# A change to a kernel

A Trainium2 kernel in raw Bass. Each change is traced through the code before it is run; then its result is given, and at the end why.

## The inputs

The reference program's inputs, by name, type and shape:

~~~text
x: float32 [4, 512, 512]
itok_BxS_13_99985: int32 [4, 512]
ctx_2048: float32 [4, 512, 512]
g_xattn: float32 [1]
g_ffn: float32 [1]
L0_ffn_W_base: float32 [512, 512]
L0_ffn_b_base: float32 [512]
L0_ffn_A_s: float32 [512, 16]
L0_ffn_B_s: float32 [16, 512]
L0_ffn_A_r: float32 [6, 512, 16]
L0_ffn_B_r: float32 [6, 16, 512]
L0_ffn_W_router: float32 [512, 6]
L0_ffn_b_router: float32 [6]
~~~

## The kernel

This version passes the check below. Parts that the changes do not touch are left out, as marked.

~~~python
from contextlib import ExitStack
import concourse.bass as bass
from concourse import mybir
ALU = mybir.AluOpType
ACT = mybir.ActivationFunctionType
AX = mybir.AxisListType
F32 = mybir.dt.float32
F32R = mybir.dt.float32r
F16 = mybir.dt.float16
I32 = mybir.dt.int32
P = 128
VOCAB = 25000
EPS = 1e-5
TOP_K = 2
EXTRA_AT = 12
def build_block(nc, x, ids, ct, gates, w_ffn, w_up, b_router, out):
    N, D = x.shape
    S = ct.shape[0]
    KC = D // P
    TILES = N // P
    EXTRAS = S - 1
    ITEMS = TILES + EXTRAS
    TPP = N // P
    PER_EXPERT = VOCAB // S
    E = b_router.shape[0]
    LORA = w_up.shape[0] - 1
    R = LORA // (E + 1)
    WN = w_ffn.shape[1]
    NA = (WN // 2 + 1) // 2 * 2
    NB = WN - NA
    BB = D - NA
    HR = BB + LORA
    assert NA <= 512 and NB <= 512 and LORA + 1 <= P and ITEMS == 19 and TILES == 16
    def tile_position(t):
        return t if t < EXTRA_AT else t + EXTRAS
    with ExitStack() as ctx:
        def sb(name, shape, dt=F32):
            return ctx.enter_context(nc.sbuf_tensor(name, shape, dt))
        def bank(name):
            return ctx.enter_context(nc.psum_tensor(name, [P, 512], F32))
        def sem(name):
            return ctx.enter_context(nc.semaphore(name))
        xg = sb("xg", [P, ITEMS * D])
        ct_split = sb("ct_split", [P, S * KC * 2 * D], F32R)
        ct_stage = sb("ct_stage", [P, 2, KC, D])
        w_stage = sb("w_stage", [P, KC, WN])
        w_split = sb("w_split", [P, KC, 2, WN], F32R)
        up_stage = sb("up_stage", [P, D])
        up_split = sb("up_split", [P, 2, D], F32R)
        h = sb("h", [P, D])
        hT = sb("hT", [P, 2, D], F32R)
        silu = sb("silu", [P, D])
        act = sb("act", [P, D])
        actT = sb("actT", [P, 2, D], F32R)
# ... lines 55 to 63 left out
        before = sb("before", [P, P], F16)
        ones = sb("ones", [P, P], F16)
        first_row = sb("first_row", [P, P], F16)
        iota_row = sb("iota_row", [P, P], F16)
# ... lines 68 to 79 left out
        slot_lo = sb("slot_lo", [P, TPP], I32)
# ... lines 81 to 85 left out
        lo_onehot = sb("lo_onehot", [P, TPP, P], F16)
# ... lines 87 to 97 left out
        gates_t = sb("gates_t", [P, 2])
        br = sb("br", [P, E])
# ... lines 100 to 110 left out
        z_ps, hT_ps, actT_ps, y_ps = bank("z_ps"), bank("hT_ps"), bank("actT_ps"), bank("y_ps")
        ffn_a = [bank("ffn_a0"), bank("ffn_a1")]
        ffn_b = [bank("ffn_b0"), bank("ffn_b1")]
        hwT_ps = actT_ps
        sort_ps, perm_ps, lead_ps = ffn_a[0], ffn_a[1], ffn_b[0]
        ids_loaded, gates_loaded, br_loaded = sem("ids_loaded"), sem("gates_loaded"), sem("br_loaded")
        ct_loaded = [sem(f"ct_loaded{s}") for s in range(S)]
        w_loaded, up_loaded = sem("w_loaded"), sem("up_loaded")
# ... lines 119 to 121 left out
        consts_ready = sem("consts_ready")
        pool_step = sem("pool_step")
        dve_step = sem("dve_step")
        gates_ready = sem("gates_ready")
        totals_ready, bases_done = sem("totals_ready"), sem("bases_done")
        perm_in_ready, perm_done = sem("perm_in_ready"), sem("perm_done")
        rows_ready, keys_ready, lead_done, tables_ready = (
            sem("rows_ready"), sem("keys_ready"), sem("lead_done"), sem("tables_ready"))
        ct_hi_ready, ct_lo_ready = sem("ct_hi_ready"), sem("ct_lo_ready")
        w_hi_ready, w_lo_ready = sem("w_hi_ready"), sem("w_lo_ready")
        stats_ready, rstd_ready, h_ready = sem("stats_ready"), sem("rstd_ready"), sem("h_ready")
        hT_done, hT_hi_ready, hT_lo_ready = sem("hT_done"), sem("hT_hi_ready"), sem("hT_lo_ready")
        z_done, silu_ready, act_ready = sem("z_done"), sem("silu_ready"), sem("act_ready")
# ... lines 135 to 139 left out
        ffn_done, max_ready, exp_ready = sem("ffn_done"), sem("max_ready"), sem("exp_ready")
        hw_ready, hwT_done, hwT_hi_ready, hwT_lo_ready = (
            sem("hw_ready"), sem("hwT_done"), sem("hwT_hi_ready"), sem("hwT_lo_ready"))
        up_done, out_ready = sem("up_done"), sem("out_ready")
        bn_ready, bn2_ready = sem("bn_ready"), sem("bn2_ready")
        router_step = sem("router_step")
        block = ctx.enter_context(nc.Block())
        CONSTS = 12
        def cols(tensor, position, width=D):
            return tensor[:, bass.ds(position * width, width)]
        @block.sync
        def _(sp):
            sp.dma_start(ids_sb[:], ids.rearrange("(p c) -> p c", c=TPP)).then_inc(ids_loaded, 16)
            sp.dma_start(gates_raw[:], gates.partition_broadcast(P)).then_inc(gates_loaded, 16)
            for s in range(S):
                if s >= 2:
                    sp.wait_ge(ct_hi_ready, s - 1)
                    sp.wait_ge(ct_lo_ready, s - 1)
                sp.dma_start(ct_stage[:, s % 2],
                             ct[s].rearrange("(k p) n -> p k n", p=P)).then_inc(ct_loaded[s], 16)
            sp.dma_start(w_stage[:], w_ffn.rearrange("(k p) n -> p k n", p=P)).then_inc(w_loaded, 16)
            sp.wait_ge(consts_ready, CONSTS)
            sp.dma_start(up_stage[0:LORA + 1, :], w_up).then_inc(up_loaded, 16)
            sp.dma_start(br[:], b_router.partition_broadcast(P)).then_inc(br_loaded, 16)
            for q in range(ITEMS):
                sp.wait_ge(x_landed[q], 16)
                sp.sem_inc(x_ready, 1)
            sp.wait_ge(out_stored, 16 * TILES)
        @block.gpsimd
        def _(pool):
            nc.gpsimd.memset(before[:], 1.0).then_inc(pool_step, 1)
            nc.gpsimd.memset(scan_keep[:], 1.0).then_inc(pool_step, 1)
            nc.gpsimd.iota(iota_row[:], [[1, P]], base=0, channel_multiplier=0,
                           allow_small_or_imprecise_dtypes=True).then_inc(consts_ready, 1)
            nc.gpsimd.iota(no_key[:, 0, :], [[1, TPP]], base=0, channel_multiplier=TPP,
                           allow_small_or_imprecise_dtypes=True).then_inc(consts_ready, 1)
            nc.gpsimd.iota(tile_starts[:], [[P, TILES - 1]], base=P, channel_multiplier=0,
                           allow_small_or_imprecise_dtypes=True).then_inc(consts_ready, 1)
# ... lines 178 to 187 left out
            nc.gpsimd.affine_select(out=before[:], in_=before[:], compare_op=ALU.is_gt, fill=0.0,
                                    base=0, pattern=[[1, P]], channel_multiplier=-1
                                    ).then_inc(consts_ready, 1)
            keep = scan_keep[:].rearrange("p (s c) -> p s c", c=TPP)
            nc.gpsimd.affine_select(out=keep, in_=keep, compare_op=ALU.is_gt, fill=0.0, base=0,
                                    pattern=[[0, S], [1, TPP]], channel_multiplier=0
                                    ).then_inc(consts_ready, 1)
            pool.wait_ge(pool_step, 4)
            nc.gpsimd.affine_select(out=ident[:], in_=ident[:], compare_op=ALU.not_equal, fill=1.0,
                                    base=0, pattern=[[-1, P]], channel_multiplier=1
                                    ).then_inc(consts_ready, 1)
            nc.gpsimd.affine_select(out=pair_least[:], in_=pair_least[:], compare_op=ALU.is_ge,
                                    fill=-1.5e-38, base=0, pattern=[[-1, E], [1, E]],
                                    channel_multiplier=0).then_inc(consts_ready, 1)
            nc.gpsimd.memset(up_stage[:], 0.0).then_inc(consts_ready, 1)
            nc.gpsimd.memset(minus_half[:], -0.5).then_inc(consts_ready, 1)
            pool.wait_ge(consts_ready, CONSTS)
            def root(n, done, step):
                nc.gpsimd.tensor_scalar(var_eps[:], stats[:, 1:2], EPS, 1.0, ALU.add, ALU.mult
                                        ).then_inc(pool_step, 1)
                pool.wait_ge(pool_step, step)
                nc.gpsimd.tensor_tensor(rstd[:], var_eps[:], minus_half[:], ALU.pow).then_inc(done, 1)
                pool.wait_ge(done, n + 1)
            AHEAD = 3
            pool.wait_ge(rows_ready, 1)
            for q in range(ITEMS + AHEAD):
                if q < ITEMS:
# ... lines 215 to 218 left out
                if n >= 0:
                    pool.wait_ge(stats_ready, n + 1)
                    root(n, rstd_ready, 4 + n + 1)
            LAG = 4
            for n in range(TILES + LAG):
                if n < TILES:
                    pool.wait_ge(stats2_ready, n + 1)
                    root(n, rstd2_ready, 4 + ITEMS + n + 1)
                t = n - LAG
                if t >= 0:
                    q = tile_position(t)
                    pool.wait_ge(out_ready, t + 1)
                    nc.gpsimd.indirect_dma_start(
                        out, bass.IndirectOffsetOnAxis(row_index[:, q:q + 1], 0), cols(xg, q), None
                    ).then_inc(out_stored, 16)
        @block.scalar
        def _(act_e):
            act_e.wait_ge(gates_loaded, 16)
            nc.scalar.activation(gates_t[:], gates_raw[:], ACT.Tanh).then_inc(gates_ready, 1)
            for s in range(S):
                act_e.wait_ge(ct_loaded[s], 16)
                dst = cols(ct_split, s, KC * 2 * D).rearrange("p (k h n) -> p k h n", k=KC, h=2)
                nc.scalar.activation(dst[:, :, 0, :], ct_stage[:, s % 2], ACT.Copy
                                     ).then_inc(ct_hi_ready, 1)
            act_e.wait_ge(w_loaded, 16)
            nc.scalar.activation(w_split[:, :, 0, :], w_stage[:], ACT.Copy).then_inc(w_hi_ready, 1)
            act_e.wait_ge(up_loaded, 16)
            nc.scalar.activation(up_split[:, 0], up_stage[:], ACT.Copy).then_inc(w_hi_ready, 1)
            def hT_hi(q):
                act_e.wait_ge(hT_done, q + 1)
                nc.scalar.activation(hT[:, 0], hT_ps[:], ACT.Copy).then_inc(hT_hi_ready, 1)
            def item(q, last=False):
                act_e.wait_ge(z_done, q + 1)
                nc.scalar.activation(silu[:], z_ps[:], ACT.Silu).then_inc(silu_ready, 1)
                if not last:
                    hT_hi(q + 1)
                act_e.wait_ge(actT_done, q + 1)
                nc.scalar.activation(actT[:, 0], actT_ps[:], ACT.Copy).then_inc(actT_hi_ready, 1)
            def h2T_hi(l, parity):
                act_e.wait_ge(h2T_done, l + 1)
                nc.scalar.activation(h2T[:, parity, 0], hT_ps[:], ACT.Copy).then_inc(h2T_hi_ready, 1)
            def expo(l):
                act_e.wait_ge(max_ready, l + 1)
                nc.scalar.activation(expd[:], logits[:], ACT.Exp, bias=neg_max[:],
                                     accum_out=exp_sum[:]).then_inc(exp_ready, 1)
            def hwT_hi(l):
                act_e.wait_ge(hwT_done, l + 1)
                nc.scalar.activation(hwT[:, 0], hwT_ps[:, 0:P], ACT.Copy).then_inc(hwT_hi_ready, 1)
            hT_hi(0)
            with act_e.Fori(0, ITEMS - 1) as q:
                item(q)
            q = ITEMS - 1
            act_e.wait_ge(z_done, q + 1)
            nc.scalar.activation(silu[:], z_ps[:], ACT.Silu).then_inc(silu_ready, 1)
            h2T_hi(0, 0)
            act_e.wait_ge(actT_done, q + 1)
            nc.scalar.activation(actT[:, 0], actT_ps[:], ACT.Copy).then_inc(actT_hi_ready, 1)
            h2T_hi(1, 1)
            def tile(l, parity):
                expo(l - 1)
                h2T_hi(l + 1, 1 - parity)
                hwT_hi(l - 1)
            with act_e.Fori(1, TILES - 2, 2) as l:
                tile(l, 1)
                tile(l + 1, 0)
            for l in (TILES - 1, TILES):
                expo(l - 1)
                hwT_hi(l - 1)
        @block.tensor
        def _(pe):
            pe.wait_ge(consts_ready, CONSTS)
            pe.wait_ge(totals_ready, 1)
            nc.tensor.matmul(sort_ps[:, 0:S], before[:], totals[:], start=True, stop=False)
            nc.tensor.matmul(sort_ps[:, 0:S], ones[:], totals_before[:], start=False, stop=True)
            nc.tensor.matmul(sort_ps[:, S:2 * S], ones[:], totals_before[:], start=True, stop=True
                             ).then_inc(bases_done, 1)
            pe.wait_ge(perm_in_ready, 1)
            for c in range(TPP):
                last = nc.tensor.matmul(perm_ps[:, 0:2 * ITEMS], lo_onehot[:, c, :],
                                        item_vals[:, c].rearrange("p a b -> p (a b)"),
                                        start=(c == 0), stop=(c == TPP - 1))
            last.then_inc(perm_done, 1)
            pe.wait_ge(keys_ready, 1)
            nc.tensor.matmul(lead_ps[:, 0:ITEMS], first_row[:], row_key[:], start=True, stop=True
                             ).then_inc(lead_done, 1)
            def split_product(ps, lhs, rhs, k, first, last, lhs_chunk=True):
                at = slice(k * P, (k + 1) * P)
                nc.tensor.matmul(ps, lhs[:, 0, at], rhs(0), start=first, stop=False)
                nc.tensor.matmul(ps, lhs[:, 0, at], rhs(1), start=False, stop=False)
                return nc.tensor.matmul(ps, lhs[:, 1, at], rhs(0), start=False, stop=last)
            def transpose_chunks(ps, src):
                for k in range(KC):
                    at = slice(k * P, (k + 1) * P)
                    last = nc.tensor.transpose(ps[:, at], src[:, at], ident[:])
                return last
            def expert_product(ps, lhs, key):
                for k in range(KC):
                    last = split_product(
                        ps[:], lhs,
                        lambda part: ct_split[:, bass.ds(((key * KC + k) * 2 + part) * D, D)],
                        k, k == 0, k == KC - 1)
                return last
            def key_of(q):
                return pe.value_load(key_table[0:1, bass.ds(q, 1)], min_val=0, max_val=S - 1)
            def transpose_h(q):
                pe.wait_ge(h_ready, q + 1)
                transpose_chunks(hT_ps, h).then_inc(hT_done, 1)
            def product_z(q):
                pe.wait_ge(hT_hi_ready, q + 1)
                pe.wait_ge(hT_lo_ready, q + 1)
                expert_product(z_ps, hT, key_of(q)).then_inc(z_done, 1)
            def product_y(q):
                pe.wait_ge(actT_hi_ready, q + 1)
                pe.wait_ge(actT_lo_ready, q + 1)
                expert_product(y_ps, actT, key_of(q)).then_inc(y_done, 1)
            def transpose_act(q):
                pe.wait_ge(act_ready, q + 1)
                transpose_chunks(actT_ps, act).then_inc(actT_done, 1)
            def transpose_h2(l):
                pe.wait_ge(h2_ready, l + 1)
                transpose_chunks(hT_ps, h).then_inc(h2T_done, 1)
            def ffn_chunks(l, parity, ks):
                lhs = h2T[:, parity]
                for k in ks:
                    split_product(ffn_a[parity][:, 0:NA], lhs,
                                  lambda part: w_split[:, k, part, 0:NA], k, k == 0, k == KC - 1)
                    last = split_product(ffn_b[parity][:, 0:NB], lhs,
                                         lambda part: w_split[:, k, part, NA:WN], k, k == 0, k == KC - 1)
                return last
            def ffn_begin(l, parity):
                pe.wait_ge(h2T_hi_ready, l + 1)
                pe.wait_ge(h2T_lo_ready, l + 1)
                ffn_chunks(l, parity, (0, 1))
            def transpose_hw(l):
                pe.wait_ge(hw_ready, l + 1)
                nc.tensor.transpose(hwT_ps[:, 0:P], hw[:], ident[:]).then_inc(hwT_done, 1)
            def product_up(l, parity):
                pe.wait_ge(hwT_hi_ready, l + 1)
                pe.wait_ge(hwT_lo_ready, l + 1)
                for ps, lo_col, hi_col in ((ffn_a[parity], 0, NA), (ffn_b[parity], NA, D)):
                    for left, right in ((0, 0), (0, 1), (1, 0)):
                        last = nc.tensor.matmul(ps[:, 0:hi_col - lo_col], hwT[:, left],
                                                up_split[:, right, lo_col:hi_col],
                                                start=False, stop=(left == 1), skip_group_check=True)
                last.then_inc(up_done, 1)
            transpose_h(0)
            pe.wait_ge(ct_hi_ready, S)
            pe.wait_ge(ct_lo_ready, S)
            pe.wait_ge(tables_ready, 1)
            product_z(0)
            transpose_h(1)
            transpose_act(0)
            product_z(1)
            transpose_h(2)
            product_y(0)
            transpose_act(1)
            with pe.Fori(2, ITEMS - 1) as q:
                product_z(q)
                transpose_h(q + 1)
                pe.wait_ge(x2_ready, q - 1)
                product_y(q - 1)
                transpose_act(q)
            product_z(ITEMS - 1)
            transpose_h2(0)
            pe.wait_ge(x2_ready, ITEMS - 2)
            product_y(ITEMS - 2)
            transpose_act(ITEMS - 1)
            pe.wait_ge(w_hi_ready, 2)
            pe.wait_ge(w_lo_ready, 2)
            ffn_begin(0, 0)
            transpose_h2(1)
            ffn_chunks(0, 0, (2, 3)).then_inc(ffn_done, 1)
            pe.wait_ge(x2_ready, ITEMS - 1)
            product_y(ITEMS - 1)
            def tile(l, parity, bank_used=True, ahead=True):
                if bank_used:
                    pe.wait_ge(out_ready, l - 1)
                ffn_begin(l, parity)
                if ahead:
                    transpose_h2(l + 1)
                ffn_chunks(l, parity, (2,))
                transpose_hw(l - 1)
                ffn_chunks(l, parity, (3,)).then_inc(ffn_done, 1)
                product_up(l - 1, 1 - parity)
            tile(1, 1, bank_used=False)
            with pe.Fori(2, TILES - 3, 2) as l:
                tile(l, 0)
# ... lines 406 to 411 left out
        def _(dve):
            steps = [0]
            def after(ins):
                steps[0] += 1
                ins.then_inc(dve_step, 1)
                dve.wait_ge(dve_step, steps[0])
# ... lines 418 to 425 left out
            after(nc.vector.memset(hw[:], 0.0))
            nc.vector.memset(hw[:, LORA:LORA + 1], 1.0)
            after(nc.vector.memset(first_row[0:1, :], 1.0))
            dve.wait_ge(ids_loaded, 16)
            for s in range(1, S):
                last = ts(at_least[:, s, :], ids_sb[:], float(PER_EXPERT * (S - s)), None, ALU.is_lt)
            after(last)
            after(tt(onehot[:], at_least[:, 0:S, :], at_least[:, 1:S + 1, :], ALU.subtract))
            dve.wait_ge(consts_ready, CONSTS)
            after(nc.vector.tensor_tensor_scan(
                rank[:].rearrange("p s c -> p (s c)"), scan_keep[:],
                onehot[:].rearrange("p s c -> p (s c)"), 0.0, ALU.mult, ALU.add))
            cp(totals[:], rank[:, :, TPP - 1])
            nc.vector.tensor_tensor_scan(
                totals_before[:, 1:S], scan_ones[:, 1:S], rank[:, 0:S - 1, TPP - 1], 0.0,
                ALU.mult, ALU.add).then_inc(totals_ready, 1)
            after(nc.vector.tensor_reduce(no_key[:, 1, :], at_least[:, 1:S, :].rearrange("p s c -> p c s"),
                                          axis=AX.X, op=ALU.add))
# ... lines 444 to 455 left out
            for a in range(2):
                tt(item_vals[:, :, a, :], in_item[:],
                   no_key[:, a, :].unsqueeze(2).to_broadcast([P, TPP, ITEMS]), ALU.mult)
            tt(lo_onehot[:], iota_row[:].unsqueeze(1).to_broadcast([P, TPP, P]),
               slot_lo[:].unsqueeze(2).to_broadcast([P, TPP, P]), ALU.is_equal).then_inc(perm_in_ready, 1)
            dve.wait_ge(perm_done, 1)
            cp(row_index[:], perm_ps[:, 0:ITEMS]).then_inc(rows_ready, 1)
            cp(row_key[:], perm_ps[:, ITEMS:2 * ITEMS]).then_inc(keys_ready, 1)
            after(ts(past_extras[:], item_tile[:], float(EXTRA_AT), float(EXTRAS), ALU.is_ge, ALU.mult))
            tt(target_table[:], item_tile[:], past_extras[:], ALU.add)
            dve.wait_ge(lead_done, 1)
            after(cp(item_key[:], lead_ps[:, 0:ITEMS]))
            extra = slice(EXTRA_AT, EXTRA_AT + EXTRAS)
            after(tt(starts_inside[:], item_key[:, extra], extra_key[:], ALU.not_equal))
            after(cp(item_key[:, extra], extra_key[:]))
            cp(key_table[:], item_key[:]).then_inc(tables_ready, 1)
            after(tt(gate_mask[:], row_key[:], item_key[:], ALU.is_equal))
            after(tt(gate_mask[:, extra], gate_mask[:, extra], starts_inside[:], ALU.mult))
            dve.wait_ge(gates_ready, 1)
            after(ts(gate_mask[:], gate_mask[:], gates_t[:, 0:1], None, ALU.mult))
            def item_stats(q):
                dve.wait_ge(x_ready, q + 1)
                nc.vector.bn_stats(bn[:], cols(xg, q)).then_inc(bn_ready, 1)
            def aggregate(done):
                nc.vector.bn_aggr(stats[:], bn[:]).then_inc(done, 1)
            def item_norm(q):
                dve.wait_ge(rstd_ready, q + 1)
                ts(h[:], cols(xg, q), stats[:, 0:1], rstd[:],
                   ALU.subtract, ALU.mult).then_inc(h_ready, 1)
            def hT_lo(q):
                dve.wait_ge(hT_hi_ready, q + 1)
                tt(hT[:, 1], hT_ps[:], hT[:, 0].bitcast(F32), ALU.subtract).then_inc(hT_lo_ready, 1)
            def activate(q, bn_sem=None, bn_count=0):
                if bn_sem is not None:
                    dve.wait_ge(bn_sem, bn_count)
                dve.wait_ge(silu_ready, q + 1)
                tt(act[:], z_ps[:], silu[:], ALU.mult).then_inc(act_ready, 1)
            def actT_lo(q):
                dve.wait_ge(actT_hi_ready, q + 1)
                tt(actT[:, 1], actT_ps[:], actT[:, 0].bitcast(F32), ALU.subtract).then_inc(actT_lo_ready, 1)
            def add_product(q, target):
                dve.wait_ge(y_done, q + 1)
                rows = cols(xg, target)
                nc.vector.scalar_tensor_tensor(rows, y_ps[:], gate_mask[:, bass.ds(q, 1)], rows,
                                               ALU.mult, ALU.add).then_inc(x2_ready, 1)
            def target_of(q):
                return dve.value_load(target_table[0:1, bass.ds(q, 1)], min_val=0, max_val=ITEMS - 1)
            def ct_lo(s):
                dve.wait_ge(ct_hi_ready, s + 1)
                dst = cols(ct_split, s, KC * 2 * D).rearrange("p (k h n) -> p k h n", k=KC, h=2)
                tt(dst[:, :, 1, :], ct_stage[:, s % 2], dst[:, :, 0, :].bitcast(F32), ALU.subtract
                   ).then_inc(ct_lo_ready, 1)
            ct_lo(0)
            ct_lo(1)
            item_stats(0)
            dve.wait_ge(bn_ready, 1)
            aggregate(stats_ready)
            ct_lo(2)
            item_norm(0)
            item_stats(1)
            dve.wait_ge(bn_ready, 2)
            aggregate(stats_ready)
            ct_lo(3)
            hT_lo(0)
            item_norm(1)
            dve.wait_ge(w_hi_ready, 2)
            tt(w_split[:, :, 1, :], w_stage[:], w_split[:, :, 0, :].bitcast(F32), ALU.subtract
               ).then_inc(w_lo_ready, 1)
            tt(up_split[:, 1], up_stage[:], up_split[:, 0].bitcast(F32), ALU.subtract
               ).then_inc(w_lo_ready, 1)
            def item(q, first=False):
                item_stats(q + 2)
                activate(q, bn_ready, q + 3)
                aggregate(stats_ready)
                hT_lo(q + 1)
                item_norm(q + 2)
                if not first:
                    add_product(q - 1, target_of(q - 1))
                actT_lo(q)
            item(0, first=True)
            with dve.Fori(1, EXTRA_AT + 1) as q:
                item(q)
            dve.wait_ge(x_ready, ITEMS)
            with dve.Fori(EXTRA_AT + 1, ITEMS - 2) as q:
                dve.wait_ge(x2_ready, q - 1)
                item(q)
            def tile_stats(p):
                nc.vector.bn_stats(bn[:], cols(xg, p)).then_inc(bn2_ready, 1)
            def tile_norm(l, p):
                dve.wait_ge(rstd2_ready, l + 1)
                ts(h[:], cols(xg, p), stats[:, 0:1], rstd[:],
                   ALU.subtract, ALU.mult).then_inc(h2_ready, 1)
            def h2T_lo(l, parity):
                dve.wait_ge(h2T_hi_ready, l + 1)
                tt(h2T[:, parity, 1], hT_ps[:], h2T[:, parity, 0].bitcast(F32), ALU.subtract
                   ).then_inc(h2T_lo_ready, 1)
            RSTEPS = 7
            def route(l, parity):
                ps = ffn_b[parity]
                n = [l * RSTEPS]
                def done(ins):
                    n[0] = n[0] + 1
                    ins.then_inc(router_step, 1)
                    dve.wait_ge(router_step, n[0])
                dve.wait_ge(ffn_done, l + 1)
                done(tt(logits[:], ps[:, HR:HR + E], br[:], ALU.add))
                nc.vector.tensor_reduce(neg_max[:], logits[:], axis=AX.X, op=ALU.max, negate=True
                                        ).then_inc(max_ready, 1)
                done(tt(pair_diff[:], logits[:].unsqueeze(1).to_broadcast([P, E, E]),
                        logits[:].unsqueeze(2).to_broadcast([P, E, E]), ALU.subtract))
                done(tt(beats[:], pair_diff[:], pair_least[:], ALU.is_gt))
                done(nc.vector.tensor_reduce(beaten_by[:], beats[:], axis=AX.X, op=ALU.add))
                dve.wait_ge(exp_ready, l + 1)
                nc.vector.reciprocal(exp_inv[:], exp_sum[:]).then_inc(router_step, 1)
                n[0] = n[0] + 1
                done(nc.vector.scalar_tensor_tensor(chosen[:], beaten_by[:], float(TOP_K), expd[:],
                                                    ALU.is_lt, ALU.mult))
                done(ts(weights[:, 1:], chosen[:], exp_inv[:], None, ALU.mult))
                tt(hw[:, 0:LORA].rearrange("p (e r) -> p e r", r=R),
                   ps[:, BB:BB + LORA].rearrange("p (e r) -> p e r", r=R),
                   weights[:].unsqueeze(2).to_broadcast([P, E + 1, R]), ALU.mult).then_inc(hw_ready, 1)
            def hwT_lo(l):
                dve.wait_ge(hwT_hi_ready, l + 1)
                tt(hwT[:, 1], hwT_ps[:, 0:P], hwT[:, 0].bitcast(F32), ALU.subtract
                   ).then_inc(hwT_lo_ready, 1)
            def finish(l, p, parity):
                dve.wait_ge(up_done, l + 1)
                for ps, lo_col, hi_col in ((ffn_a[parity], 0, NA), (ffn_b[parity], NA, D)):
                    rows = xg[:, bass.ds(p * D + lo_col, hi_col - lo_col)]
                    last = nc.vector.scalar_tensor_tensor(rows, ps[:, 0:hi_col - lo_col], gates_t[:, 1:2], rows,
                                                          ALU.mult, ALU.add)
                last.then_inc(out_ready, 1)
            q = ITEMS - 2
            dve.wait_ge(x2_ready, q - 1)
            tile_stats(0)
# ... lines 591 to 608 left out
            tile_norm(2, 2)
            dve.wait_ge(br_loaded, 16)
            add_product(q, q)
            def tile(l, parity, finish_at=None, ahead_at=None, lo=True):
                route(l - 1, 1 - parity)
                if ahead_at is not None:
                    tile_stats(ahead_at)
                    dve.wait_ge(bn2_ready, l + 3)
                if finish_at is not None:
                    finish(l - 2, finish_at, parity)
                if ahead_at is not None:
                    aggregate(stats2_ready)
                if lo:
                    h2T_lo(l + 1, 1 - parity)
                if ahead_at is not None:
                    tile_norm(l + 2, ahead_at)
                hwT_lo(l - 1)
            tile(1, 1, ahead_at=3)
            dve.wait_ge(x2_ready, ITEMS)
            with dve.Fori(2, EXTRA_AT - 3, 2) as l:
                tile(l, 0, l - 2, l + 2)
                tile(l + 1, 1, l - 1, l + 3)
            with dve.Fori(EXTRA_AT - 2, TILES - 3, 2) as l:
                tile(l, 0, l - 2, l + 2 + EXTRAS)
                tile(l + 1, 1, l - 1, l + 3 + EXTRAS)
            tile(TILES - 2, 0, tile_position(TILES - 4))
            tile(TILES - 1, 1, tile_position(TILES - 3), lo=False)
            tile(TILES, 0, tile_position(TILES - 2), lo=False)
            finish(TILES - 1, tile_position(TILES - 1), 1)
def kernel(x, itok_BxS_13_99985, ctx_2048, g_xattn, g_ffn, L0_ffn_W_base, L0_ffn_b_base, L0_ffn_A_s,
           L0_ffn_B_s, L0_ffn_A_r, L0_ffn_B_r, L0_ffn_W_router, L0_ffn_b_router):
    import concourse.bacc as bacc
    import numpy as np
    from concourse.bass_utils import run_bass_kernel_spmd
    D = x.shape[-1]
    arrays = {
        "x_rows": np.asarray(x).reshape(-1, D),
        "ids": np.asarray(itok_BxS_13_99985).reshape(-1),
        "ct": np.asarray(ctx_2048)[::-1].transpose(0, 2, 1),
        "gates": np.concatenate([np.asarray(g_xattn), np.asarray(g_ffn)]),
        "w_ffn": np.concatenate(
            [np.asarray(L0_ffn_W_base), np.asarray(L0_ffn_A_s),
             np.asarray(L0_ffn_A_r).transpose(1, 0, 2).reshape(D, -1), np.asarray(L0_ffn_W_router)], axis=1),
        "w_up": np.concatenate(
            [np.asarray(L0_ffn_B_s), np.asarray(L0_ffn_B_r).reshape(-1, D),
             np.asarray(L0_ffn_b_base)[None]], axis=0),
        "b_router": np.asarray(L0_ffn_b_router),
    }
    arrays = {name: np.ascontiguousarray(a) for name, a in arrays.items()}
    nc = bacc.Bacc("TRN2", target_bir_lowering=False, num_devices=1)
    args = [nc.dram_tensor(name, a.shape, mybir.dt.from_np(a.dtype), kind="ExternalInput").ap()
            for name, a in arrays.items()]
    out = nc.dram_tensor("out", arrays["x_rows"].shape, F32, kind="ExternalOutput").ap()
    build_block(nc, args[0], args[1], args[2], args[3], args[4], args[5], args[6], out)
    r = run_bass_kernel_spmd(nc, [arrays], core_ids=[0])
    return r.results[0]["out"].reshape(x.shape)
~~~

## The check

Each version is built for the chip and then run in the instruction-level simulator with its race detector on. The run must end, and the outputs must be finite and agree with the reference within bounds. A version can fail by a data race, a semaphore race, a deadlock, NaN or inf, wrong values, a read of memory that it has not written, or a refusal by the build. The simulator fills memory that was never written with NaN and refuses most reads of bytes that still belong to an earlier tile.

## Change 1, to the kernel above

~~~diff
--- before.py
+++ after.py
@@ -42,12 +42,13 @@
             return ctx.enter_context(nc.semaphore(name))
         xg = sb("xg", [P, ITEMS * D])
         ct_split = sb("ct_split", [P, S * KC * 2 * D], F32R)
-        ct_stage = sb("ct_stage", [P, 2, KC, D])
-        w_stage = sb("w_stage", [P, KC, WN])
-        w_split = sb("w_split", [P, KC, 2, WN], F32R)
-        up_stage = sb("up_stage", [P, D])
+        ct_stage = sb("ct_stage", [P, S, KC, D])
+        w_split = sb("w_split", [P, KC * 2 * WN], F32R)
         up_split = sb("up_split", [P, 2, D], F32R)
+        w_stage = ct_stage[:, 0:2].rearrange("p s k n -> p (s k n)")[:, 0:KC * WN]
+        up_stage = ct_stage[:, 2, 0, :]
         h = sb("h", [P, D])
+        scaled = sb("scaled", [P, D])
         hT = sb("hT", [P, 2, D], F32R)
         silu = sb("silu", [P, D])
         act = sb("act", [P, D])
@@ -123,6 +124,7 @@
         pool_step = sem("pool_step")
         dve_step = sem("dve_step")
         gates_ready = sem("gates_ready")
+        up_zeroed = sem("up_zeroed")
         totals_ready, bases_done = sem("totals_ready"), sem("bases_done")
         perm_in_ready, perm_done = sem("perm_in_ready"), sem("perm_done")
         rows_ready, keys_ready, lead_done, tables_ready = (
@@ -140,11 +142,11 @@
         ffn_done, max_ready, exp_ready = sem("ffn_done"), sem("max_ready"), sem("exp_ready")
         hw_ready, hwT_done, hwT_hi_ready, hwT_lo_ready = (
             sem("hw_ready"), sem("hwT_done"), sem("hwT_hi_ready"), sem("hwT_lo_ready"))
-        up_done, out_ready = sem("up_done"), sem("out_ready")
+        up_done, scaled_ready, out_ready = sem("up_done"), sem("scaled_ready"), sem("out_ready")
         bn_ready, bn2_ready = sem("bn_ready"), sem("bn2_ready")
         router_step = sem("router_step")
         block = ctx.enter_context(nc.Block())
-        CONSTS = 12
+        CONSTS = 11
         def cols(tensor, position, width=D):
             return tensor[:, bass.ds(position * width, width)]
         @block.sync
@@ -152,14 +154,7 @@
             sp.dma_start(ids_sb[:], ids.rearrange("(p c) -> p c", c=TPP)).then_inc(ids_loaded, 16)
             sp.dma_start(gates_raw[:], gates.partition_broadcast(P)).then_inc(gates_loaded, 16)
             for s in range(S):
-                if s >= 2:
-                    sp.wait_ge(ct_hi_ready, s - 1)
-                    sp.wait_ge(ct_lo_ready, s - 1)
-                sp.dma_start(ct_stage[:, s % 2],
-                             ct[s].rearrange("(k p) n -> p k n", p=P)).then_inc(ct_loaded[s], 16)
-            sp.dma_start(w_stage[:], w_ffn.rearrange("(k p) n -> p k n", p=P)).then_inc(w_loaded, 16)
-            sp.wait_ge(consts_ready, CONSTS)
-            sp.dma_start(up_stage[0:LORA + 1, :], w_up).then_inc(up_loaded, 16)
+                sp.dma_start(ct_stage[:, s], ct[s].rearrange("(k p) n -> p k n", p=P)).then_inc(ct_loaded[s], 16)
             sp.dma_start(br[:], b_router.partition_broadcast(P)).then_inc(br_loaded, 16)
             for q in range(ITEMS):
                 sp.wait_ge(x_landed[q], 16)
@@ -199,7 +194,6 @@
             nc.gpsimd.affine_select(out=pair_least[:], in_=pair_least[:], compare_op=ALU.is_ge,
                                     fill=-1.5e-38, base=0, pattern=[[-1, E], [1, E]],
                                     channel_multiplier=0).then_inc(consts_ready, 1)
-            nc.gpsimd.memset(up_stage[:], 0.0).then_inc(consts_ready, 1)
             nc.gpsimd.memset(minus_half[:], -0.5).then_inc(consts_ready, 1)
             pool.wait_ge(consts_ready, CONSTS)
             def root(n, done, step):
@@ -219,7 +213,7 @@
                 if n >= 0:
                     pool.wait_ge(stats_ready, n + 1)
                     root(n, rstd_ready, 4 + n + 1)
-            LAG = 4
+            LAG = 3
             for n in range(TILES + LAG):
                 if n < TILES:
                     pool.wait_ge(stats2_ready, n + 1)
@@ -227,6 +221,9 @@
                 t = n - LAG
                 if t >= 0:
                     q = tile_position(t)
+                    pool.wait_ge(scaled_ready, 2 * (t + 1))
+                    nc.gpsimd.tensor_tensor(cols(xg, q), scaled[:], cols(xg, q), ALU.add
+                                            ).then_inc(out_ready, 1)
                     pool.wait_ge(out_ready, t + 1)
                     nc.gpsimd.indirect_dma_start(
                         out, bass.IndirectOffsetOnAxis(row_index[:, q:q + 1], 0), cols(xg, q), None
@@ -235,15 +232,14 @@
         def _(act_e):
             act_e.wait_ge(gates_loaded, 16)
             nc.scalar.activation(gates_t[:], gates_raw[:], ACT.Tanh).then_inc(gates_ready, 1)
+            nc.scalar.preload_act_table(ACT.Silu)
             for s in range(S):
                 act_e.wait_ge(ct_loaded[s], 16)
                 dst = cols(ct_split, s, KC * 2 * D).rearrange("p (k h n) -> p k h n", k=KC, h=2)
-                nc.scalar.activation(dst[:, :, 0, :], ct_stage[:, s % 2], ACT.Copy
-                                     ).then_inc(ct_hi_ready, 1)
-            act_e.wait_ge(w_loaded, 16)
-            nc.scalar.activation(w_split[:, :, 0, :], w_stage[:], ACT.Copy).then_inc(w_hi_ready, 1)
-            act_e.wait_ge(up_loaded, 16)
-            nc.scalar.activation(up_split[:, 0], up_stage[:], ACT.Copy).then_inc(w_hi_ready, 1)
+                nc.scalar.activation(dst[:, :, 0, :], ct_stage[:, s], ACT.Copy).then_inc(ct_hi_ready, 1)
+            def w_hi(k):
+                nc.scalar.activation(w_split[:, bass.ds(k * 2 * WN, WN)], cols(w_stage, k, WN), ACT.Copy
+                                     ).then_inc(w_hi_ready, 1)
             def hT_hi(q):
                 act_e.wait_ge(hT_done, q + 1)
                 nc.scalar.activation(hT[:, 0], hT_ps[:], ACT.Copy).then_inc(hT_hi_ready, 1)
@@ -264,26 +260,49 @@
             def hwT_hi(l):
                 act_e.wait_ge(hwT_done, l + 1)
                 nc.scalar.activation(hwT[:, 0], hwT_ps[:, 0:P], ACT.Copy).then_inc(hwT_hi_ready, 1)
+            def scale_out(l, parity):
+                act_e.wait_ge(up_done, l + 1)
+                for ps, lo_col, hi_col in ((ffn_a[parity], 0, NA), (ffn_b[parity], NA, D)):
+                    nc.scalar.activation(scaled[:, lo_col:hi_col], ps[:, 0:hi_col - lo_col], ACT.Copy,
+                                         scale=gates_t[:, 1:2]).then_inc(scaled_ready, 1)
             hT_hi(0)
-            with act_e.Fori(0, ITEMS - 1) as q:
+            act_e.wait_ge(ct_lo_ready, 2)
+            act_e.dma_start(w_stage.rearrange("p (k n) -> p k n", k=KC),
+                            w_ffn.rearrange("(k p) n -> p k n", p=P)).then_inc(w_loaded, 16)
+            act_e.wait_ge(up_zeroed, 1)
+            act_e.dma_start(up_stage[0:LORA + 1, :], w_up).then_inc(up_loaded, 16)
+            item(0)
+            act_e.wait_ge(w_loaded, 16)
+            with act_e.Fori(1, 1 + KC) as q:
+                item(q)
+                w_hi(q - 1)
+            act_e.wait_ge(up_loaded, 16)
+            nc.scalar.activation(up_split[:, 0], up_stage, ACT.Copy).then_inc(w_hi_ready, 1)
+            with act_e.Fori(1 + KC, ITEMS - 1) as q:
                 item(q)
             q = ITEMS - 1
             act_e.wait_ge(z_done, q + 1)
             nc.scalar.activation(silu[:], z_ps[:], ACT.Silu).then_inc(silu_ready, 1)
+            nc.scalar.preload_act_table(ACT.Exp)
             h2T_hi(0, 0)
             act_e.wait_ge(actT_done, q + 1)
             nc.scalar.activation(actT[:, 0], actT_ps[:], ACT.Copy).then_inc(actT_hi_ready, 1)
             h2T_hi(1, 1)
-            def tile(l, parity):
-                expo(l - 1)
-                h2T_hi(l + 1, 1 - parity)
-                hwT_hi(l - 1)
-            with act_e.Fori(1, TILES - 2, 2) as l:
-                tile(l, 1)
-                tile(l + 1, 0)
-            for l in (TILES - 1, TILES):
+            def tile(l, parity, scaled_used=True, ahead=True):
                 expo(l - 1)
                 hwT_hi(l - 1)
+                if ahead:
+                    h2T_hi(l + 1, 1 - parity)
+                if scaled_used:
+                    act_e.wait_ge(out_ready, l - 1)
+                scale_out(l - 1, 1 - parity)
+            tile(1, 1, scaled_used=False)
+            with act_e.Fori(2, TILES - 3, 2) as l:
+                tile(l, 0)
+                tile(l + 1, 1)
+            tile(TILES - 2, 0)
+            tile(TILES - 1, 1, ahead=False)
+            tile(TILES, 0, ahead=False)
         @block.tensor
         def _(pe):
             pe.wait_ge(consts_ready, CONSTS)
@@ -292,8 +311,8 @@
             nc.tensor.matmul(sort_ps[:, 0:S], ones[:], totals_before[:], start=False, stop=True)
             nc.tensor.matmul(sort_ps[:, S:2 * S], ones[:], totals_before[:], start=True, stop=True
                              ).then_inc(bases_done, 1)
-            pe.wait_ge(perm_in_ready, 1)
             for c in range(TPP):
+                pe.wait_ge(perm_in_ready, c + 1)
                 last = nc.tensor.matmul(perm_ps[:, 0:2 * ITEMS], lo_onehot[:, c, :],
                                         item_vals[:, c].rearrange("p a b -> p (a b)"),
                                         start=(c == 0), stop=(c == TPP - 1))
@@ -323,10 +342,10 @@
             def transpose_h(q):
                 pe.wait_ge(h_ready, q + 1)
                 transpose_chunks(hT_ps, h).then_inc(hT_done, 1)
-            def product_z(q):
+            def product_z(q, key=None):
                 pe.wait_ge(hT_hi_ready, q + 1)
                 pe.wait_ge(hT_lo_ready, q + 1)
-                expert_product(z_ps, hT, key_of(q)).then_inc(z_done, 1)
+                expert_product(z_ps, hT, key_of(q) if key is None else key).then_inc(z_done, 1)
             def product_y(q):
                 pe.wait_ge(actT_hi_ready, q + 1)
                 pe.wait_ge(actT_lo_ready, q + 1)
@@ -337,13 +356,16 @@
             def transpose_h2(l):
                 pe.wait_ge(h2_ready, l + 1)
                 transpose_chunks(hT_ps, h).then_inc(h2T_done, 1)
+            def w_cols(k, part, lo_col, hi_col):
+                at = (k * 2 + part) * WN
+                return w_split[:, at + lo_col:at + hi_col]
             def ffn_chunks(l, parity, ks):
                 lhs = h2T[:, parity]
                 for k in ks:
                     split_product(ffn_a[parity][:, 0:NA], lhs,
-                                  lambda part: w_split[:, k, part, 0:NA], k, k == 0, k == KC - 1)
+                                  lambda part: w_cols(k, part, 0, NA), k, k == 0, k == KC - 1)
                     last = split_product(ffn_b[parity][:, 0:NB], lhs,
-                                         lambda part: w_split[:, k, part, NA:WN], k, k == 0, k == KC - 1)
+                                         lambda part: w_cols(k, part, NA, WN), k, k == 0, k == KC - 1)
                 return last
             def ffn_begin(l, parity):
                 pe.wait_ge(h2T_hi_ready, l + 1)
@@ -362,12 +384,15 @@
                                                 start=False, stop=(left == 1), skip_group_check=True)
                 last.then_inc(up_done, 1)
             transpose_h(0)
+            pe.wait_ge(tables_ready, 1)
+            key = key_of(0)
+            pe.wait_ge(ct_hi_ready, key + 1)
+            pe.wait_ge(ct_lo_ready, key + 1)
+            product_z(0, key)
+            transpose_h(1)
+            transpose_act(0)
             pe.wait_ge(ct_hi_ready, S)
             pe.wait_ge(ct_lo_ready, S)
-            pe.wait_ge(tables_ready, 1)
-            product_z(0)
-            transpose_h(1)
-            transpose_act(0)
             product_z(1)
             transpose_h(2)
             product_y(0)
@@ -383,8 +408,8 @@
             pe.wait_ge(x2_ready, ITEMS - 2)
             product_y(ITEMS - 2)
             transpose_act(ITEMS - 1)
-            pe.wait_ge(w_hi_ready, 2)
-            pe.wait_ge(w_lo_ready, 2)
+            pe.wait_ge(w_hi_ready, KC + 1)
+            pe.wait_ge(w_lo_ready, KC + 1)
             ffn_begin(0, 0)
             transpose_h2(1)
             ffn_chunks(0, 0, (2, 3)).then_inc(ffn_done, 1)
@@ -392,14 +417,14 @@
             product_y(ITEMS - 1)
             def tile(l, parity, bank_used=True, ahead=True):
                 if bank_used:
-                    pe.wait_ge(out_ready, l - 1)
+                    pe.wait_ge(scaled_ready, 2 * (l - 1))
                 ffn_begin(l, parity)
                 if ahead:
                     transpose_h2(l + 1)
+                transpose_hw(l - 1)
                 ffn_chunks(l, parity, (2,))
-                transpose_hw(l - 1)
+                product_up(l - 1, 1 - parity)
                 ffn_chunks(l, parity, (3,)).then_inc(ffn_done, 1)
-                product_up(l - 1, 1 - parity)
             tile(1, 1, bank_used=False)
             with pe.Fori(2, TILES - 3, 2) as l:
                 tile(l, 0)
@@ -426,6 +451,11 @@
             after(nc.vector.memset(hw[:], 0.0))
             nc.vector.memset(hw[:, LORA:LORA + 1], 1.0)
             after(nc.vector.memset(first_row[0:1, :], 1.0))
+            def ct_lo(s):
+                dve.wait_ge(ct_hi_ready, s + 1)
+                dst = cols(ct_split, s, KC * 2 * D).rearrange("p (k h n) -> p k h n", k=KC, h=2)
+                tt(dst[:, :, 1, :], ct_stage[:, s], dst[:, :, 0, :].bitcast(F32), ALU.subtract
+                   ).then_inc(ct_lo_ready, 1)
             dve.wait_ge(ids_loaded, 16)
             for s in range(1, S):
                 last = ts(at_least[:, s, :], ids_sb[:], float(PER_EXPERT * (S - s)), None, ALU.is_lt)
@@ -456,11 +486,13 @@
             for a in range(2):
                 tt(item_vals[:, :, a, :], in_item[:],
                    no_key[:, a, :].unsqueeze(2).to_broadcast([P, TPP, ITEMS]), ALU.mult)
-            tt(lo_onehot[:], iota_row[:].unsqueeze(1).to_broadcast([P, TPP, P]),
-               slot_lo[:].unsqueeze(2).to_broadcast([P, TPP, P]), ALU.is_equal).then_inc(perm_in_ready, 1)
+            for c in range(TPP):
+                ts(lo_onehot[:, c, :], iota_row[:], slot_lo[:, c:c + 1], None, ALU.is_equal
+                   ).then_inc(perm_in_ready, 1)
             dve.wait_ge(perm_done, 1)
             cp(row_index[:], perm_ps[:, 0:ITEMS]).then_inc(rows_ready, 1)
             cp(row_key[:], perm_ps[:, ITEMS:2 * ITEMS]).then_inc(keys_ready, 1)
+            ct_lo(0)
             after(ts(past_extras[:], item_tile[:], float(EXTRA_AT), float(EXTRAS), ALU.is_ge, ALU.mult))
             tt(target_table[:], item_tile[:], past_extras[:], ALU.add)
             dve.wait_ge(lead_done, 1)
@@ -500,29 +532,24 @@
                                                ALU.mult, ALU.add).then_inc(x2_ready, 1)
             def target_of(q):
                 return dve.value_load(target_table[0:1, bass.ds(q, 1)], min_val=0, max_val=ITEMS - 1)
-            def ct_lo(s):
-                dve.wait_ge(ct_hi_ready, s + 1)
-                dst = cols(ct_split, s, KC * 2 * D).rearrange("p (k h n) -> p k h n", k=KC, h=2)
-                tt(dst[:, :, 1, :], ct_stage[:, s % 2], dst[:, :, 0, :].bitcast(F32), ALU.subtract
-                   ).then_inc(ct_lo_ready, 1)
-            ct_lo(0)
+            def first_rows(q):
+                item_stats(q)
+                dve.wait_ge(bn_ready, q + 1)
+                aggregate(stats_ready)
+            def w_lo(k):
+                dve.wait_ge(w_hi_ready, k + 1)
+                tt(w_split[:, bass.ds((k * 2 + 1) * WN, WN)], cols(w_stage, k, WN),
+                   w_split[:, bass.ds(k * 2 * WN, WN)].bitcast(F32), ALU.subtract).then_inc(w_lo_ready, 1)
+            first_rows(0)
             ct_lo(1)
-            item_stats(0)
-            dve.wait_ge(bn_ready, 1)
-            aggregate(stats_ready)
+            item_norm(0)
+            first_rows(1)
+            hT_lo(0)
             ct_lo(2)
-            item_norm(0)
-            item_stats(1)
-            dve.wait_ge(bn_ready, 2)
-            aggregate(stats_ready)
+            item_norm(1)
+            dve.wait_ge(ct_lo_ready, 3)
+            nc.vector.memset(up_stage, 0.0).then_inc(up_zeroed, 1)
             ct_lo(3)
-            hT_lo(0)
-            item_norm(1)
-            dve.wait_ge(w_hi_ready, 2)
-            tt(w_split[:, :, 1, :], w_stage[:], w_split[:, :, 0, :].bitcast(F32), ALU.subtract
-               ).then_inc(w_lo_ready, 1)
-            tt(up_split[:, 1], up_stage[:], up_split[:, 0].bitcast(F32), ALU.subtract
-               ).then_inc(w_lo_ready, 1)
             def item(q, first=False):
                 item_stats(q + 2)
                 activate(q, bn_ready, q + 3)
@@ -533,7 +560,12 @@
                     add_product(q - 1, target_of(q - 1))
                 actT_lo(q)
             item(0, first=True)
-            with dve.Fori(1, EXTRA_AT + 1) as q:
+            with dve.Fori(1, 1 + KC) as q:
+                item(q)
+                w_lo(q - 1)
+            dve.wait_ge(w_hi_ready, KC + 1)
+            tt(up_split[:, 1], up_stage, up_split[:, 0].bitcast(F32), ALU.subtract).then_inc(w_lo_ready, 1)
+            with dve.Fori(1 + KC, EXTRA_AT + 1) as q:
                 item(q)
             dve.wait_ge(x_ready, ITEMS)
             with dve.Fori(EXTRA_AT + 1, ITEMS - 2) as q:
@@ -578,13 +610,6 @@
                 dve.wait_ge(hwT_hi_ready, l + 1)
                 tt(hwT[:, 1], hwT_ps[:, 0:P], hwT[:, 0].bitcast(F32), ALU.subtract
                    ).then_inc(hwT_lo_ready, 1)
-            def finish(l, p, parity):
-                dve.wait_ge(up_done, l + 1)
-                for ps, lo_col, hi_col in ((ffn_a[parity], 0, NA), (ffn_b[parity], NA, D)):
-                    rows = xg[:, bass.ds(p * D + lo_col, hi_col - lo_col)]
-                    last = nc.vector.scalar_tensor_tensor(rows, ps[:, 0:hi_col - lo_col], gates_t[:, 1:2], rows,
-                                                          ALU.mult, ALU.add)
-                last.then_inc(out_ready, 1)
             q = ITEMS - 2
             dve.wait_ge(x2_ready, q - 1)
             tile_stats(0)
@@ -609,32 +634,29 @@
             tile_norm(2, 2)
             dve.wait_ge(br_loaded, 16)
             add_product(q, q)
-            def tile(l, parity, finish_at=None, ahead_at=None, lo=True):
+            def tile(l, parity, ahead_at=None, lo=True):
                 route(l - 1, 1 - parity)
                 if ahead_at is not None:
                     tile_stats(ahead_at)
                     dve.wait_ge(bn2_ready, l + 3)
-                if finish_at is not None:
-                    finish(l - 2, finish_at, parity)
+                hwT_lo(l - 1)
                 if ahead_at is not None:
                     aggregate(stats2_ready)
                 if lo:
                     h2T_lo(l + 1, 1 - parity)
                 if ahead_at is not None:
                     tile_norm(l + 2, ahead_at)
-                hwT_lo(l - 1)
             tile(1, 1, ahead_at=3)
             dve.wait_ge(x2_ready, ITEMS)
             with dve.Fori(2, EXTRA_AT - 3, 2) as l:
-                tile(l, 0, l - 2, l + 2)
-                tile(l + 1, 1, l - 1, l + 3)
+                tile(l, 0, l + 2)
+                tile(l + 1, 1, l + 3)
             with dve.Fori(EXTRA_AT - 2, TILES - 3, 2) as l:
-                tile(l, 0, l - 2, l + 2 + EXTRAS)
-                tile(l + 1, 1, l - 1, l + 3 + EXTRAS)
-            tile(TILES - 2, 0, tile_position(TILES - 4))
-            tile(TILES - 1, 1, tile_position(TILES - 3), lo=False)
-            tile(TILES, 0, tile_position(TILES - 2), lo=False)
-            finish(TILES - 1, tile_position(TILES - 1), 1)
+                tile(l, 0, l + 2 + EXTRAS)
+                tile(l + 1, 1, l + 3 + EXTRAS)
+            tile(TILES - 2, 0)
+            tile(TILES - 1, 1, lo=False)
+            tile(TILES, 0, lo=False)
 def kernel(x, itok_BxS_13_99985, ctx_2048, g_xattn, g_ffn, L0_ffn_W_base, L0_ffn_b_base, L0_ffn_A_s,
            L0_ffn_B_s, L0_ffn_A_r, L0_ffn_B_r, L0_ffn_W_router, L0_ffn_b_router):
     import concourse.bacc as bacc
~~~

### Trace

1. Hunks in order.
- `ct_stage` gets S slots. `w_stage` becomes a view of slots 0-1 and `up_stage` a view of slot 2. `w_split` is flat; `scaled` is new.
- Semaphores `up_zeroed` and `scaled_ready` are new; CONSTS goes from 12 to 11.
- SP loses the stage waits and the weight loads, which ACT now issues.
- Pool loses one memset, LAG becomes 3, and Pool adds `scaled` into `xg` and increments `out_ready`.
- ACT gets table preloads, `w_hi` in a loop, `scale_out`, and reordered tiles.
- PE: per-chunk `perm_in_ready`, `product_z(0, key)` behind `key + 1`, weight counts KC+1, bank wait on `scaled_ready`, `product_up` before the last chunk.
- DVE: 16 one-hot instructions, `ct_lo` moved and interleaved, `w_lo` loop, `up_stage` zeroing, `finish` gone, `hwT_lo` earlier.

2. Constants. One increment of `consts_ready` is removed with the `up_stage` memset and CONSTS drops by one. That memset did not feed `pool_step`, so `wait_ge(pool_step, 4)` keeps its count.

3. Size of the views. D is 512, since transposes fill banks through `hT_ps[:]`, and chunks (0,1),(2,3) give KC=4. Slots 0-1 hold 2·4·512 = 4096 elements. NA and NB are at most 512, so WN ≤ 1024 and KC·WN ≤ 4096. `w_stage` never reaches slot 2, and `up_stage` is its first 512 elements. `ct_stage` grows by 16 KiB and `scaled` adds 2 KiB, while at least 10 KiB goes. The large buffers are 38 KiB `xg`, 64 KiB `ct_split`, 32 KiB stage, and about 20 KiB `w_split`; with the 2-8 KiB ones, roughly 190 of 208 KiB is reached.

4. Does the weight DMA overwrite slots still being read? ACT runs `wait_ge(ct_lo_ready, 2)` first. `ct_lo(1)` itself waits `ct_hi_ready` 2, and ACT's reads waited for `ct_loaded[0]` and `[1]`. Both readers and both earlier writers are finished. For slot 2, DVE waits `ct_lo_ready` 3, zeroes it, and ACT waits `up_zeroed` before the load. The partial-row load therefore lands on zeros, and `up_loaded` guards the copy of all 128 partitions.

5. Can this start-up lock? ACT finishes four `ct_hi`, then `hT_hi(0)` needs PE's transpose of `h`. DVE reaches `item_norm(0)` after `ct_lo(1)`; Pool supplies rstd 1. Then `hT_lo(0)` needs `hT_hi(0)`, which ACT runs before waiting `up_zeroed`. DVE goes on through `ct_lo(2)`, `item_norm(1)`, and the memset without needing z. ACT is released. `item_norm(1)` overwrites `h` only after `hT_lo(0)`, which implies `hT_done` 1. No cycle.

6. Early `product_z(0, key)`. With key 0 it needs `ct_hi_ready` 1 and `ct_lo_ready` 1; with key 3 it needs 4 of each. Both semaphores have one in-order producer, in order of s. `ct_lo(2)` may still write `ct_split` at slot 2 while PE reads slot 0; the bytes are disjoint. All later products follow the waits for S. `tables_ready` now precedes `key_of(0)`.

7. One-hot split. Chunk c reads `lo_onehot[:, c, :]` behind `perm_in_ready` c+1: 1 at c=0, 8 at c=7, 16 at c=15. `item_vals` is written earlier on the same FIFO engine. The new operand `slot_lo[:, c:c + 1]` is an I32 pointer scalar; the Trainium skill's page on DVE scalar operands says any 1/2/4-byte dtype is read and converted, and values under 128 are exact. The lines producing `slot_lo` are left out; two `item_vals` operations stand between them and the first read.

8. Weight loop. ACT q=1 does `item(1)`, `w_hi(0)`; q=4 does `w_hi(3)`, count 4; then `up_split` makes 5. DVE's `w_lo(q-1)` waits q, after its own `item(q)`, whose ACT counterpart precedes `w_hi(q-1)`. DVE's final wait is 5, giving `w_lo_ready` 5. PE waits KC+1 = 5 on both. Flat offsets (2k+part)·WN agree in writer and reader. Item loops are 1-4, 5-17 on ACT and 1-4, 5-12, 13-16 on DVE, the former ranges.

9. Output path. ACT tile(1) gives `scaled_ready` 2 for row tile 0; Pool at n=3, t=0 waits 2, adds, sets `out_ready` 1. ACT tile(2) waits `out_ready` 1 before overwriting `scaled`. Middle, l=8: ACT waits 7, produced by t=6 at n=9, whose root needs DVE tile(7). Last, l=16: waits 15, t=14 at n=17; t=15 at n=18 waits 32. TILES+LAG = 19 trips cover it.
Does Pool block DVE? `tile_norm(3)` in DVE tile(1) needs rstd2 4, from n=3, and that root precedes the t=0 wait. In general root n=l+2 sits behind t=l-2, which needs ACT tile(l-1). That tile waits on `out_ready` l-2, already supplied at n=l. No cycle.

10. PSUM reuse. PE tile l waits `scaled_ready` 2(l-1), meaning both halves of tile l-2 are read. For l=2 this is 2. DVE's route(l-2) read `ffn_b` before `hw_ready`, hence before `up_done`. `product_up(l-1)` uses parity 1-parity while chunks use parity; its first matmul has `start=False` over columns already written, so the partial sum remains. ACT's `scale_out(l-1)` and DVE's route(l) touch opposite parity banks. The next `transpose_hw` follows `product_up`, which waited for both `hwT` readers.

11. Tile reorder. PE transposes h2(l+1), then hw(l-1). ACT handles hwT first, then h2T, and DVE matches with `hwT_lo` before `h2T_lo`. PE reaches `transpose_hw` without needing ACT's h2T copy; `product_up(l-1)` needs only hwT. `tile_norm(l+2)` still follows `h2T_lo(l+1)`. `bn2_ready` still guards `aggregate`. ACT tiles run 1, 2-13, 14, 15, 16; `h2T_hi` ends at 15. PE's closing lines are left out and unchanged.

12. New engine operands. The Pool add uses SBUF only and keeps each partition. Its write to `xg` follows DVE's norm of those rows through h2, PE and ACT. The DMA waits `out_ready` t+1. `scale=gates_t[:, 1:2]` is a [P,1] pointer, which ACTIVATE takes; `gates_t` was finished long before, through `gates_ready` and DVE. Copy's handling of such a scale in the builder is not detailed by the Trainium skill, but scale is a general operand.

13. Weighing: no fault followed to failure. The residual doubt is builder acceptance of the I32 scalar and the Copy scale. The riskiest new access is the weight DMA into slots 0-1, closed by `act_e.wait_ge(ct_lo_ready, 2)`. The forecast is a pass.

Verdict before the run: it passes the check (chance of passing: 81 in 100).

### Result

The version passed the check.

## Why change 1 passed

A near version deadlocked:

~~~text
DeadlockException: Deadlock detected!
simulate(): machine quiescent with 31 timeline(s) still parked — deadlock:
  core 0 I-140: parked on SemWait { wait: SyncWait { sync_type: semaphore, id: 147, ant_name: Some("stats_ready"), wait_mode: sem_ge_imm, wait_value: Some(1), wait_reg: None }, receive_overhead_ns: 35 }
  core 0 I-1839: parked on SemWait { wait: SyncWait { sync_type: semaphore, id: 128, ant_name: Some("x_ready"), wait_mode: sem_ge_imm, wait_value: Some(1), wait_reg: None }, receive_overhead_ns: 7 }
[cut]
~~~

From that version to this one:

~~~diff
--- before.py
+++ after.py
@@ -157,9 +157,4 @@
                 sp.dma_start(ct_stage[:, s], ct[s].rearrange("(k p) n -> p k n", p=P)).then_inc(ct_loaded[s], 16)
             sp.dma_start(br[:], b_router.partition_broadcast(P)).then_inc(br_loaded, 16)
-            sp.wait_ge(ct_lo_ready, 2)
-            sp.dma_start(w_stage.rearrange("p (k n) -> p k n", k=KC),
-                         w_ffn.rearrange("(k p) n -> p k n", p=P)).then_inc(w_loaded, 16)
-            sp.wait_ge(up_zeroed, 1)
-            sp.dma_start(up_stage[0:LORA + 1, :], w_up).then_inc(up_loaded, 16)
             for q in range(ITEMS):
                 sp.wait_ge(x_landed[q], 16)
@@ -272,4 +267,9 @@
                                          scale=gates_t[:, 1:2]).then_inc(scaled_ready, 1)
             hT_hi(0)
+            act_e.wait_ge(ct_lo_ready, 2)
+            act_e.dma_start(w_stage.rearrange("p (k n) -> p k n", k=KC),
+                            w_ffn.rearrange("(k p) n -> p k n", p=P)).then_inc(w_loaded, 16)
+            act_e.wait_ge(up_zeroed, 1)
+            act_e.dma_start(up_stage[0:LORA + 1, :], w_up).then_inc(up_loaded, 16)
             item(0)
             act_e.wait_ge(w_loaded, 16)
@@ -547,6 +547,7 @@
             hT_lo(0)
             ct_lo(2)
+            item_norm(1)
+            dve.wait_ge(ct_lo_ready, 3)
             nc.vector.memset(up_stage, 0.0).then_inc(up_zeroed, 1)
-            item_norm(1)
             ct_lo(3)
             def item(q, first=False):
~~~

The easiest break is start-up. SP is the only printed source of `x_ready`: `sp.wait_ge(x_landed[q], 16)` then `sp.sem_inc(x_ready, 1)`. DVE runs `first_rows(0)`, whose `item_stats(0)` waits `x_ready` 1, before `ct_lo(1)`, which makes `ct_lo_ready` 2.

In the near version SP ran `sp.wait_ge(ct_lo_ready, 2)` before the relay loop. SP needed `ct_lo(1)`, DVE needed SP's relay, and neither could move. The message fits: I-1839 is parked on `x_ready` 1, which is DVE's wait, and I-140 on `stats_ready` 1, likely Pool's wait for the aggregate behind it. `sp.wait_ge(up_zeroed, 1)` would close a second cycle, since the memset follows `first_rows(1)`, which needs `x_ready` 2 (not run alone).

Here both loads and waits stand on ACT after `hT_hi(0)`. SP reaches the relay after DMA issues only, so `x_ready` rises, DVE runs `ct_lo(1)`, and ACT's `act_e.wait_ge(ct_lo_ready, 2)` is met. That wait still keeps the weight load off slots 0 and 1 until their readers finish. ACT's wait for `up_zeroed` is met too: `hT_hi(0)` is already issued, and DVE needs nothing later from ACT before the memset. The deciding rule comes from the code and the message: a wait holds everything later in that engine's stream.

On a chip. No chip run of this version is shown, and a pass in the simulator leaves that open.

The trace in hindsight. The forecast was right. Step 5 asked the right question and correctly placed `hT_hi(0)` before ACT's wait on `up_zeroed`. It started DVE at `item_norm(0)`, though, and left out `first_rows(0)`, its wait on `x_ready` 1, and SP's relay, so the link that broke the near version was not traced. Step 4 covers the overwrite risk of the moved loads. The recount of step 9 holds: t=6 runs at n=9, t=14 at n=17, and there are 19 trips. The pass settles step 13's doubts, the I32 scalar and the Copy scale, for the build and simulator. Step 7 rested on left-out `slot_lo` lines, step 11 on PE's left-out closing tiles.

To carry over. When a staging buffer is reused and its refill gets a wait, list what the issuing engine does after that wait, and check that the awaited producer needs none of it first, semaphore relays included.
